# Slot bookkeeping for the PSUM tiles shared by interleaved node-update generators in the GNN layers

A Trainium2 kernel in Tile, reviewed for correctness before it was run.

## The reference

~~~python
import numpy as np
import jax
import jax.numpy as jnp
def _softmax(x, axis=-1):
    return jax.nn.softmax(x, axis=axis)
def _gelu(x):
    return jax.nn.gelu(x, approximate=True)
def _silu(x):
    return jax.nn.silu(x)
def _sigmoid(x):
    return jax.nn.sigmoid(x)
def _layernorm(x, axis=-1, eps=1e-05):
    m = jnp.mean(x, axis=axis, keepdims=True)
    v = jnp.var(x, axis=axis, keepdims=True)
    return (x - m) / jnp.sqrt(v + eps)
def _scatter_add(tgt, idx, src, axis=0):
    return tgt.at[idx].add(src)
def _segment_sum(src, seg, n):
    return jax.ops.segment_sum(src, seg, n)
kernel_name = 'mk_gnn_ffn_d1_gnn_r8_8cf8da'
def setup_inputs(seed: int=0):
    np.random.seed(seed)
    _w = jnp.asarray
    def _rec_inputs():
        import jax
        import jax.numpy as jnp
        _gk = jax.random.key(seed)
        x = -0.0002117 + 1 * jax.random.normal(jax.random.fold_in(_gk, 1), (12500, 256), jnp.float32)
        src = jax.random.randint(jax.random.fold_in(_gk, 2), (200000,), 0, 12500, jnp.int32)
        dst = jnp.minimum((12500 * jax.random.uniform(jax.random.fold_in(_gk, 3), (200000,)) ** 2.0).astype(jnp.int32), 99999)
        _o = jnp.argsort(dst, stable=True)
        src = src[_o]
        dst = dst[_o]
        return (x, src, dst)
    x, src, dst = _rec_inputs()
    def _L0_gnn_setup():
        import jax, jax.numpy as jnp
        import numpy as np
        N_NODES = 12500
        N_EDGES = 200000
        D = 256
        def _sage_layer(x, src, dst, inv_deg, W_self, W_neigh, b):
            agg = jax.ops.segment_sum(x[src], dst, num_segments=N_NODES)
            mean = agg * inv_deg[:, None]
            return x @ W_self + mean @ W_neigh + b
        key = jax.random.key(seed)
        ks = jax.random.split(key, 16)
        inp = {'features': jax.random.normal(ks[0], (N_NODES, D), dtype=jnp.float32), 'src': jax.random.randint(ks[1], (N_EDGES,), 0, N_NODES, dtype=jnp.int32), 'dst': jax.random.randint(ks[2], (N_EDGES,), 0, N_NODES, dtype=jnp.int32)}
        scale = 1.0 / np.sqrt(D)
        for i in range(3):
            inp[f'W{i}_self'] = jax.random.normal(ks[3 + 4 * i], (D, D), dtype=jnp.float32) * scale
            inp[f'W{i}_neigh'] = jax.random.normal(ks[4 + 4 * i], (D, D), dtype=jnp.float32) * scale
            inp[f'b{i}'] = jnp.zeros((D,), dtype=jnp.float32)
        return inp
    _L0_gnn_all = _L0_gnn_setup()
    _L0_gnn_in = {k: v for k, v in _L0_gnn_all.items() if k in ('W0_self', 'W0_neigh', 'b0', 'W1_self', 'W1_neigh', 'b1', 'W2_self', 'W2_neigh', 'b2')}
    del _L0_gnn_all
    def _L0_ffn_setup():
        import jax, jax.numpy as jnp
        import numpy as np
        B, S, D = (8, 512, 256)
        H = 4 * D
        CAPACITY = 0.5
        key = jax.random.key(seed)
        ks = jax.random.split(key, 6)
        x = jax.random.normal(ks[0], (B, S, D), dtype=jnp.float32)
        attention_mask = jnp.zeros((B, 1, 1, S), dtype=jnp.float32)
        wr = jax.random.normal(ks[1], (D, 1), dtype=jnp.float32) * 0.02
        br = jnp.zeros((1,), dtype=jnp.float32)
        w1 = jax.random.normal(ks[2], (D, H), dtype=jnp.float32) * 0.02
        b1 = jnp.zeros((H,), dtype=jnp.float32)
        w2 = jax.random.normal(ks[3], (H, D), dtype=jnp.float32) * 0.02
        b2 = jnp.zeros((D,), dtype=jnp.float32)
        return {'x': x, 'attention_mask': attention_mask, 'wr': wr, 'br': br, 'w1': w1, 'b1': b1, 'w2': w2, 'b2': b2}
    _L0_ffn_all = _L0_ffn_setup()
    _L0_ffn_in = {k: v for k, v in _L0_ffn_all.items() if k in ('attention_mask', 'wr', 'br', 'w1', 'b1', 'w2', 'b2')}
    del _L0_ffn_all
    return {'x': x, 'src': src, 'dst': dst, 'L0_gnn_W0_self': _L0_gnn_in['W0_self'], 'L0_gnn_W0_neigh': _L0_gnn_in['W0_neigh'], 'L0_gnn_b0': _L0_gnn_in['b0'], 'L0_gnn_W1_self': _L0_gnn_in['W1_self'], 'L0_gnn_W1_neigh': _L0_gnn_in['W1_neigh'], 'L0_gnn_b1': _L0_gnn_in['b1'], 'L0_gnn_W2_self': _L0_gnn_in['W2_self'], 'L0_gnn_W2_neigh': _L0_gnn_in['W2_neigh'], 'L0_gnn_b2': _L0_gnn_in['b2'], 'L0_ffn_attention_mask': _L0_ffn_in['attention_mask'], 'L0_ffn_wr': _L0_ffn_in['wr'], 'L0_ffn_br': _L0_ffn_in['br'], 'L0_ffn_w1': _L0_ffn_in['w1'], 'L0_ffn_b1': _L0_ffn_in['b1'], 'L0_ffn_w2': _L0_ffn_in['w2'], 'L0_ffn_b2': _L0_ffn_in['b2']}
def reference(x, src, dst, L0_gnn_W0_self, L0_gnn_W0_neigh, L0_gnn_b0, L0_gnn_W1_self, L0_gnn_W1_neigh, L0_gnn_b1, L0_gnn_W2_self, L0_gnn_W2_neigh, L0_gnn_b2, L0_ffn_attention_mask, L0_ffn_wr, L0_ffn_br, L0_ffn_w1, L0_ffn_b1, L0_ffn_w2, L0_ffn_b2):
    import jax
    import jax.numpy as jnp
    def _L0_gnn_ref(features, src, dst, W0_self, W0_neigh, b0, W1_self, W1_neigh, b1, W2_self, W2_neigh, b2):
        import jax, jax.numpy as jnp
        import numpy as np
        N_NODES = 12500
        N_EDGES = 200000
        D = 256
        def _sage_layer(x, src, dst, inv_deg, W_self, W_neigh, b):
            agg = jax.ops.segment_sum(x[src], dst, num_segments=N_NODES)
            mean = agg * inv_deg[:, None]
            return x @ W_self + mean @ W_neigh + b
        deg = jax.ops.segment_sum(jnp.ones_like(src, dtype=features.dtype), dst, num_segments=N_NODES)
        inv_deg = 1.0 / jnp.maximum(deg, 1.0)
        h = _sage_layer(features, src, dst, inv_deg, W0_self, W0_neigh, b0)
        h = jax.nn.relu(h)
        h = _sage_layer(h, src, dst, inv_deg, W1_self, W1_neigh, b1)
        h = jax.nn.relu(h)
        h = _sage_layer(h, src, dst, inv_deg, W2_self, W2_neigh, b2)
        return h
    def _L0_ffn_ref(x, attention_mask, wr, br, w1, b1, w2, b2):
        import jax, jax.numpy as jnp
        import numpy as np
        B, S, D = (8, 512, 256)
        H = 4 * D
        CAPACITY = 0.5
        b, s, d = x.shape
        weights = (jnp.einsum('bsd,do->bso', x, wr) + br)[..., 0]
        k = max(1, int(CAPACITY * s))
        kk = k - 1 if k > 1 else 1
        _, idx = jax.lax.top_k(weights, k)
        sel_idx = idx[:, :kk]
        sel = jnp.take_along_axis(x, sel_idx[:, :, None], axis=1)
        h = jax.nn.gelu(jnp.einsum('bkd,dh->bkh', sel, w1) + b1)
        y = jnp.einsum('bkh,hd->bkd', h, w2) + b2
        w_sel = jnp.take_along_axis(weights, sel_idx, axis=1)
        y = y * w_sel[..., None]
        batch_idx = jnp.arange(b)[:, None]
        processed = jnp.zeros_like(x).at[batch_idx, sel_idx].set(y)
        return processed + x
    x = x + _L0_gnn_ref(_layernorm(x, axis=-1), src, dst, L0_gnn_W0_self, L0_gnn_W0_neigh, L0_gnn_b0, L0_gnn_W1_self, L0_gnn_W1_neigh, L0_gnn_b1, L0_gnn_W2_self, L0_gnn_W2_neigh, L0_gnn_b2)
    x = x + _L0_ffn_ref(_layernorm(x, axis=-1)[None], L0_ffn_attention_mask, L0_ffn_wr, L0_ffn_br, L0_ffn_w1, L0_ffn_b1, L0_ffn_w2, L0_ffn_b2)[0]
    return x
_drawn_inputs = setup_inputs
def setup_inputs(seed=0):
    import zlib
    import numpy as np
    out = dict(_drawn_inputs(seed))
    spreads = {'L0_gnn_b0': (0.0, 0.1),
     'L0_gnn_b1': (0.0, 0.1),
     'L0_gnn_b2': (0.0, 0.1),
     'L0_ffn_b1': (0.0, 0.8),
     'L0_ffn_b2': (0.0, 0.8)}
    factors = {'L0_ffn_wr': 3.464, 'L0_ffn_w1': 7.937, 'L0_ffn_w2': 7.428}
    for name, (base, spread) in spreads.items():
        noise = np.random.default_rng([zlib.crc32(name.encode()), seed]).standard_normal(out[name].shape)
        drawn = base * np.exp(spread * noise) if base else spread * noise
        out[name] = jnp.asarray(drawn.astype(out[name].dtype))
    for name, factor in factors.items():
        out[name] = (out[name] * factor).astype(out[name].dtype)
    return out
~~~

## The kernel before

This version deadlocked:

~~~text
DeadlockException: Deadlock detected!
Tile tp_9245 (needed by I-9246, InstMatmult from kernel.py::892) is waiting for a slot of tag 'tp' (without tag= or offset=, a tile's tag is its name) of pool 'fpp' (bufs=1); all of that tag's slots are held by tp_9188.
Tile gr_9479 (needed by I-9483, InstDMACopy from kernel.py::573) is waiting for a slot of tag 'gr' (without tag= or offset=, a tile's tag is its name) of pool 'fs' (bufs=4); all of that tag's slots are held by gr_9120, gr_9207, gr_9302, gr_9381.
If the tiles on a line above must be live at the same time, raise bufs= for their tag or give some of them another tag.
  line 1302, in kernel: with tile.TileContext(nc) as tc:
~~~

Parts that the change does not touch are left out, as marked.

~~~python
import math
from contextlib import ExitStack
import numpy as np
import concourse.bass as bass
from concourse import mybir
from concourse.bass import ds
F32 = mybir.dt.float32
F16 = mybir.dt.float16
I32 = mybir.dt.int32
AF = mybir.ActivationFunctionType
OP = mybir.AluOpType
AX = mybir.AxisListType
PSUM = bass.MemoryType.PSUM
DRAM = bass.MemoryType.DRAM
DVE = mybir.EngineType.DVE
N = 12500
D = 256
E = 200000
NT = 98
NP = NT * 128
BLK = 256
NB = (N + BLK - 1) // BLK
G = 4
GE = 128 * G
NG = (E + GE - 1) // GE
NCH = NG * G
EF = E // 128
W = 128
SPAN = 3 * BLK
H = 1024
KK = N // 2 - 1
NS = (KK + 127) // 128
S0 = 1024.0
LAG = 2
BULK0 = 560e3
MIX = 0.7
SCRATCH = 50432
TH = 5
ZW = 257
DD = (1792, 3072, 3072)
DA = max(DD)
SUB = 64
NSUB = DA // SUB
HG = 7
QD = DD[0] // 128
def bcols(b):
    return min(BLK, N - BLK * b)
def trows(t):
# ... lines 49 to 78 left out
PLAN, QC = count_plan()
NSL = 128 * QC
C_ID, C_QA, C_J, C_LIM = 0, 128, 128 + QC + QD + 1, 128 + 2 * QC + QD + 1
C_N = C_LIM + QC
F_TRI, F_TS, F_IOTA, F_P, F_SL = 0, 128, 256, 384, 385
F_PAD = F_SL + NS
F_N = F_PAD + NT
# ... lines 86 to 109 left out
class Gnn:
    def __init__(self, tc, x, src, dst, Wm, b, wr, br, w1, b1, w2, b2, cst, cstf, ep, aw, out, force_slow=False):
        self.tc, self.nc = tc, tc.nc
        self.x, self.src, self.dst, self.Wm, self.b = x, src, dst, Wm, b
# ... lines 114 to 116 left out
    def build(self):
        tc = self.tc
        with ExitStack() as ctx:
            self.cp = ctx.enter_context(tc.tile_pool(name="const", bufs=1))
            self.dram = ctx.enter_context(tc.tile_pool(name="dram", bufs=1, space=DRAM))
            dbg = getattr(self, "dbg", {})
            def d(shape, dt, name):
                return dbg[name] if name in dbg else self.dram.tile(shape, dt, name=name)
# ... lines 125 to 133 left out
            with tc.tile_pool(name="big", bufs=1) as bp, tc.manual_schedule():
                self.R = bp.tile([128, NT, 512], F16, name="R")
# ... lines 136 to 143 left out
            with tc.tile_pool(name="late", bufs=1) as self.lp, tc.manual_schedule():
                self.select()
                self.ffn()
    def c(self, shape, dt, name):
        return self.cp.tile(shape, dt, name=name)
# ... lines 149 to 190 left out
    def pow2(self, s, si, b, n, top, pool):
        nc = self.nc
        e = pool.tile([128, 8], I32, name="p2e")
        P = b.shape[0]
        nc.vector.tensor_scalar(e[:P, :n], b.bitcast(I32), 0x7F800000, None, op0=OP.bitwise_and)
        f = pool.tile([128, 8], F32, name="p2f")
        nc.vector.tensor_copy(f[:P, :n], e[:P, :n])
        t = pool.tile([128, 8], F32, name="p2t")
        nc.vector.tensor_scalar(t[:P, :n], f[:P, :n], -1.0, float((253 + top) << 23), op0=OP.mult, op1=OP.add)
        nc.vector.tensor_copy(s.bitcast(I32), t[:P, :n])
        u = pool.tile([128, 8], F32, name="p2u")
# ... lines 202 to 208 left out
    def weights(self, wp, pp):
# ... lines 210 to 231 left out
        mx = wp.tile([128, 8], F32, name="mx")
        st = wp.tile([128, 8], F32, name="st")
# ... lines 234 to 242 left out
        for l in range(2):
            for s in range(2):
                ps = pp.tile([128, 512], F32, name="dn")
# ... lines 246 to 255 left out
        ps = pp.tile([128, 512], F32, name="dn")
        nc.tensor.matmul(ps[:, :8], self.ones32, st, start=True, stop=True)
        nc.tensor.transpose(ps[:5, 128:256], mx[:, :5], self.id32)
        q = wp.tile([128, 8], F32, name="q")
        nc.scalar.activation(q, ps[:, :8], AF.Sqrt)
        nc.scalar.activation(q[:, :4], q[:, :4], AF.Sqrt)
        m5 = wp.tile([8, 1], F32, name="m5")
        nc.vector.tensor_reduce(m5[:5], ps[:5, 128:256], AX.X, OP.max)
        d5 = wp.tile([8, 8], F32, name="d5")
        nc.vector.tensor_scalar(d5[:5, :5], self.k[:5, :5], m5[:5], None, op0=OP.mult)
        yield 1500
        ps = pp.tile([128, 512], F32, name="dn")
        nc.tensor.matmul(ps[:, :5], self.ones32[:5], d5[:5, :5], start=True, stop=True)
        B = wp.tile([128, 8], F32, name="B")
        v = nc.vector
        u = wp.tile([128, 2], F32, name="u")
# ... lines 272 to 277 left out
        v.tensor_copy(B[:, 3:8], ps[:, :5])
        v.tensor_scalar(B, B, 2.0 ** -60, 2.0 ** 60, op0=OP.max, op1=OP.min)
        self.pow2(self.S, self.SI, B, 8, 15, wp)
        S, SI, cs = self.S, self.SI, self.cs
# ... lines 282 to 304 left out
    def index_prep(self, wp, pp):
        nc, v = self.nc, self.nc.vector
        viol = self.viol
        br = wp.tile([1, NG], F32, name="br")
        bi = wp.tile([1, NG], I32, name="bi")
        nc.sync.dma_start(bi[:, 0:NG - 1], self.dst[0:GE * (NG - 1)].rearrange("(o g e) -> o g e", o=1, e=GE)[:, :, 0])
        nc.sync.dma_start(bi[:, NG - 1:NG], self.dst[GE * (NG - 1):GE * (NG - 1) + 1].rearrange("(o g) -> o g", o=1))
        epr = wp.tile([1, NG], F32, name="epr")
        nc.sync.dma_start(epr, self.ep)
        ld = []
        for a, nm, pad in ((self.dst, "d", NP - 1), (self.src, "s", 0)):
# ... lines 316 to 319 left out
            nc.sync.dma_start(t[EF - 1536:EF - 1535, 12, 0:64], a[EF * 128:E].rearrange("(p e) -> p e", p=1))
            ld.append(t)
        nx = self.rtile([128, 13, 128], I32)
        v.memset(nx[:, 12, :], NP - 1)
# ... lines 324 to 327 left out
        ps = pp.tile([128, 512], F32, name="tr")
        nc.tensor.matmul(ps[:, :NG], self.ones32[0:1], br, start=True, stop=True)
        bb = wp.tile([128, NG], F32, name="bb")
# ... lines 331 to 340 left out
        for j, out in ((1, self.srcT), (0, dT)):
            for q in range(4):
                ps = pp.tile([128, 512], F32, name="tr")
# ... lines 344 to 358 left out
        of = wp.tile([1, NG], F32, name="of")
        v.tensor_tensor(of, br, epr, op=OP.subtract)
        v.tensor_scalar(self.off, of, 0.0, float(SPAN - W), op0=OP.max, op1=OP.min)
        yield
        r = wp.tile([128, 4], F32, name="rr")
        v.memset(r, 0.0)
        v.tensor_reduce(r[96:128, 0:1], rel.rearrange("p (g j) -> p g j", j=G)[96:128, :, G - 1], AX.X, OP.max)
        v.tensor_copy(r[0:64, 1:2], rel[0:64, EF:EF + 1])
        v.tensor_reduce(r[0:1, 2:3], of, AX.X, OP.max)
        v.tensor_reduce(r[0:1, 3:4], of, AX.X, OP.min)
        yield
# ... lines 370 to 376 left out
        v.tensor_scalar(viol[:, 3:4], r[:, 3:4], 0.0, None, op0=OP.is_lt)
        for i, (g, d, op) in enumerate([(first_group(x), x - 0.5, OP.is_gt) for x in set(DD)] + [(last_group(DA), DA - 0.5, OP.is_lt)]):
            if op == OP.is_gt and g == 0:
                continue
            v.tensor_scalar(viol[:, 4 + i:5 + i], bb[:, g:g + 1], d, None, op0=op)
        v.scalar_tensor_tensor(f[0], ld[0], 0.0, nx, op0=OP.add, op1=OP.is_gt, accum_out=viol[:, 8:9])
        yield
    def queries(self, wp, pp, bb):
        nc, v = self.nc, self.nc.vector
        nq = QC + QD + 1
        one = wp.tile([128, 512], F32, name="one")
        v.memset(one, 1.0)
        jk = wp.tile([128, 512], F32, name="qj")
        c1 = wp.tile([128, nq], F32, name="qc1")
        qa = self.k[:, C_QA:C_QA + nq]
        gi = wp.tile([128, nq], I32, name="qgi")
        drow = self.dst[0:GE * (NG - 1)].rearrange("(g e) -> g e", e=GE)
        c2 = wp.tile([128, nq], F32, name="qc2")
        rows = {}
        def coarse(q0, q1):
            for q in range(q0, q1):
                v.scalar_tensor_tensor(jk[:, :NG], bb, qa[:, q:q + 1], one[:, :NG], op0=OP.is_lt, op1=OP.mult, accum_out=c1[:, q:q + 1])
            v.tensor_scalar(c1[:, q0:q1], c1[:, q0:q1], -1.0, 0.0, op0=OP.add, op1=OP.max)
            v.tensor_scalar(gi[:, q0:q1], c1[:, q0:q1], float(NG - 2), None, op0=OP.min)
        def fetch(q):
            rows[q] = wp.tile([128, 512], I32, name="qr", bufs=4)
# ... lines 403 to 409 left out
        for q in range(nq + 3):
# ... lines 411 to 416 left out
            if q == QC + 3:
                v.scalar_tensor_tensor(c2[:, :QC], c1[:, :QC], float(GE), c2[:, :QC], op0=OP.mult, op1=OP.add)
                v.tensor_tensor(c2[:, :QC], c2[:, :QC], self.k[:, C_J:C_J + QC], op=OP.add)
                si = wp.tile([128, QC], I32, name="qsi")
                v.tensor_scalar(si, c2[:, :QC], 0.0, float(E - 132), op0=OP.max, op1=OP.min)
        self.crs = self.rv(0, [128, QC, 128], I32)
        self.crd = self.rv(QC * 512, [128, QC, 132], I32)
# ... lines 424 to 430 left out
        dg = wp.tile([128, QD], F32, name="dg")
        v.tensor_tensor(dg, c2[:, QC + 1:nq], c2[:, QC:nq - 1], op=OP.subtract)
        v.tensor_scalar(dg, dg, 1.0, None, op0=OP.max)
        v.reciprocal(dg, dg)
        nc.sync.dma_start(self.INV[0:1, 0:DD[0]].rearrange("o (p j) -> (o p) j", j=QD), dg)
        vl = wp.tile([128, QC], F32, name="qvl")
        v.tensor_tensor(vl, self.crd[:, :, 128], self.k[:, C_LIM:C_LIM + QC], op=OP.is_lt)
        v.tensor_reduce(self.viol[:, 9:10], vl, AX.X, OP.max)
        yield
    def newton(self, r, sd, var, wp, P, scale):
        v = self.nc.vector
        n = r.shape[1]
        a = wp.tile([128, 4], F32, name="rs_a")
        v.reciprocal(a[:P, :n], sd)
        t = wp.tile([128, 4], F32, name="rs_t")
# ... lines 446 to 461 left out
    def phase0(self):
        nc, v = self.nc, self.nc.vector
        NX = (N + 511) // 512
        with self.tc.tile_pool(name="p0", bufs=1) as wp, self.tc.tile_pool(name="p0x", bufs=4) as xp, \
                self.tc.tile_pool(name="p0p", bufs=3, space=PSUM) as pp:
            zr = wp.tile([128, ZW], F32, name="zr")
# ... lines 468 to 473 left out
            def load(b):
                xs[b] = xp.tile([128, 4, 256], F32, name="xt", bufs=6)
# ... lines 476 to 479 left out
            def parts(b):
                n = min(512, N - 512 * b)
                nt = (n + 127) // 128
                return ((0, nt, 128),) if n % 128 == 0 else ((0, nt - 1, 128), (nt - 1, nt, n % 128))
            def stats(b):
                mv = xp.tile([128, 4, 2], F32, name="mv")
                mvs[b] = mv
                sd = xp.tile([128, 4], F32, name="sd")
                for t0, t1, p in parts(b):
                    for t in range(t0, t1):
                        bn = xp.tile([128, 6], F32, name="bn")
# ... lines 491 to 494 left out
            def newton(b):
                r = xp.tile([128, 4], F32, name="r")
                m = xp.tile([128, 4], F32, name="m")
# ... lines 498 to 502 left out
            def norm(b):
                r, m = rr.pop(b)
                rt = rts[b] = xp.tile([128, 4, 512], F16, name="rt")
# ... lines 506 to 510 left out
            def low(b):
                rt, xt = rts.pop(b), xs.pop(b)
                for t0, t1, p in parts(b):
                    for t in range(t0, t1):
                        eng = nc.gpsimd if t % 2 else v
                        eng.tensor_tensor(rt[:p, t, 256:512], xt[:p, t, :], rt[:p, t, 0:256], op=OP.subtract)
                self.rows_store(self.T[0], 512 * b, min(512, N - 512 * b), rt)
            for b in range(NX + 2):
# ... lines 519 to 526 left out
                if 1 <= b <= NX:
                    norm(b - 1)
                next(prep, None)
                next(prep, None)
            for _ in prep:
                pass
    def fast(self):
        nc, v = self.nc, self.nc.vector
        with self.tc.tile_pool(name="fs", bufs=2) as self.fp, self.tc.tile_pool(name="fpp", bufs=2, space=PSUM) as self.pp:
            self.alt = 0
            self.wgen = self.weights(self.fp, self.pp)
            self.stored = set()
            self.now = 0
            self.built = 0
            bulk = chain(self.wgen, self.first_bulk())
            for l in range(3):
                nxt = self.dense(l + 1) if l < 2 else None
                self.layer(l, bulk, nxt)
                bulk = nxt
            s = self.fp.tile([128, 1], F32, name="vs")
            v.tensor_reduce(s, self.viol, AX.X, OP.add)
            ps = self.pp.tile([128, 512], F32, name="dn")
            nc.tensor.matmul(ps[0:1, 0:1], s, self.ones32[:, 0:1], start=True, stop=True)
            v.tensor_scalar(self.bad, ps[0:1, 0:1], -1.0 if self.force_slow else 0.0, None, op0=OP.is_gt)
    def layer(self, l, bulk, nxt):
        nc, v = self.nc, self.nc.vector
        fp, pp = self.fp, self.pp
        planes = 3 if l == 0 else 2
        g0 = first_group(DD[l])
        b0 = DD[l] // BLK
        last = {}
        for g in range(g0, NG):
            last[epoch_of(g)] = g
        S, rows, regs, acc, sums = {}, {}, {}, {}, {}
        self.fill = fill = []
        self.hold = False
        total = 297e3 * DD[l] / 1792 if l else BULK0
        share = total / (0.96 * (NG - g0))
        def nch(g):
            return min(G, (E - g * GE + 127) // 128)
        def front(g):
            t = fp.tile([128, G, 512], F16, name="gr", bufs=4)
            s = fp.tile([128, W, G], F16, name="oh", bufs=3)
# ... lines 570 to 576 left out
        def back(g):
            t, s = rows.pop(g), S.pop(g)
            ps = pp.tile([128, 3, W], F32, name="gw")
            k = nch(g)
            for f in range(2):
                for j in range(k):
                    for h in range(2):
                        c = 256 * h + 128 * f
                        nc.tensor.matmul(ps[:, f, :], t[:, j, c:c + 128], s[:, :, j],
                                         start=(j == 0 and h == 0), stop=(j == k - 1 and h == 1))
            if l == 0:
                for j in range(k):
                    nc.tensor.matmul(ps[:, 2, :], self.ones16, s[:, :, j], start=(j == 0), stop=(j == k - 1))
            sums[g] = ps
        def add(g):
            ps = sums.pop(g)
            e = epoch_of(g)
            if e not in acc:
                while any(u.n < (3 if l == 0 else 2) and u.key < max(acc) for u in fill if u.key is not None):
                    self.step(False, True)
                a = fp.tile([128, 3, SPAN], F32, name="acc")
                if acc:
                    p = max(acc)
                    n = SPAN - BLK * (e - p)
                    v.tensor_copy(a[:, :planes, 0:n], acc[p][:, :planes, SPAN - n:SPAN])
                    nc.scalar.activation(a[:, :planes, n:SPAN], self.zero.unsqueeze(2).to_broadcast((128, planes, SPAN - n)), AF.Copy)
                else:
                    v.memset(a[:, :planes, :], 0.0)
                acc[e] = a
            a = acc[e]
            o = regs.pop(g)
            v.tensor_tensor(a[:, :planes, ds(o, W)], a[:, :planes, ds(o, W)], ps[:, :planes, :], op=OP.add)
            if g == last[e]:
                ee = min([x for x in last if x > e], default=NB)
                for b in range(max(e, b0), ee):
                    o = BLK * (b - e)
                    fill.append(Steps(self.update(l, b, [a[:, i, o:o + bcols(b)] for i in range(planes)]), e))
        spent = 0.0
        for q, g in enumerate(range(g0, NG + LAG + 1)):
            if g < NG:
                front(g)
            p = g - LAG
            if p - 1 >= g0:
                if p - 1 not in regs:
                    k = min(4, NG - p + 1)
                    _, vs = nc.values_load_multi_w_load_instructions(
                        self.off[0:1, p - 1:p - 1 + k], engines=[DVE], min_val=0, max_val=SPAN - W,
                        skip_runtime_bounds_check_because="clamped to the range when it is worked out")
                    for i, r in enumerate(vs):
                        regs[p - 1 + i] = r
# ... lines 627 to 629 left out
            for i in range(4):
                self.now += 1040
                self.step(self.hold)
                while spent < share * (q + (i + 1) / 4):
                    c = next(bulk, None)
                    if c is None:
                        break
                    spent += c
        while True:
            for c in bulk:
                pass
            if not fill:
                break
            self.now += 500 if nxt is None else 900
            self.step(False)
            if nxt is not None:
                next(nxt)
        for c in bulk:
            pass
    def step(self, started, drain=False):
        for _ in self.wgen if self.fill else ():
            pass
        act = [u for u in self.fill[:2] if (u.n or not started) and (u.t <= self.now or drain)]
        if act:
            u = min(act, key=lambda u: u.t)
            r = u.step()
            if r is None:
                self.fill.remove(u)
            else:
                u.t = self.now + r
    def first_bulk(self):
        dense = self.dense_thirds()
        done = 0.0
        for c in self.counts():
            yield c
            done += MIX * c
            while done > 0:
                d = next(dense, None)
                if d is None:
                    done = 0
                    break
# ... lines 671 to 675 left out
    def counts(self):
# ... lines 677 to 679 left out
        F = 4 * NSL
# ... lines 681 to 690 left out
        V = [rv(o + 1568 * i, [128, 784], F16) for i in range(4)]
        o += 4 * 1568
        L = [rv(o + 1024 * i, [128, 128, 4], F16) for i in range(4)]
# ... lines 694 to 705 left out
        for q in range(0, QC, 4):
            n = 128 * min(4, QC - q)
            x = slice(128 * q, 128 * q + n)
            for t, out in ((t1, i3), (t2, None)):
                ps = pp.tile([128, 512], F32, name="dn")
                for i in range(0, n, 128):
                    nc.tensor.transpose(ps[:, i:i + 128], t[:, 128 * q + i:128 * q + i + 128], self.id32)
                yield 1000
                if out is not None:
                    nc.scalar.activation(out[:, x], ps[:, :n], AF.Copy)
                else:
                    v.tensor_tensor(t2[:, x], ps[:, :n], ar[:, x], op=OP.subtract)
        v.tensor_scalar(i1, i3, 127, None, op0=OP.bitwise_and)
# ... lines 719 to 741 left out
        for n, (s, w, c, bt, end) in enumerate(todo):
# ... lines 743 to 746 left out
            for j, (a, jj, cc) in enumerate(bt):
                o = (a - SUB * s) % 4
                if jj == 0 and o == 0:
                    ps = pp.tile([128, 98, 4], F32, name="bw")
                nc.tensor.matmul(ps[:, :, o:o + w], L[n % 4][:, :, j], vn[:, :, j], start=(jj == 0), stop=(jj == cc - 1))
                if jj == cc - 1 and o + w == 4:
                    x = a + w - 4 - SUB * s
                    nc.scalar.activation(sg[:, :, x:x + 4], ps, AF.Copy)
# ... lines 755 to 758 left out
    def dense_thirds(self):
        nc, v = self.nc, self.nc.vector
        fp, pp = self.fp, self.pp
        R = self.rv(0, [128, TH * HG, 512], F16)
        part = self.rv(TH * HG * 1024, [128, 2, DD[0]], F32)
        blocks = [(c, min(512, DD[0] - c)) for c in range(0, DD[0], 512)]
        thirds = [range(j, min(j + TH, NT // HG)) for j in range(0, NT // HG, TH)]
        todo = [(t, i, j) for t in range(len(thirds)) for i in range(len(blocks)) for j in thirds[t]]
        at = {}
        def load(q):
# ... lines 769 to 774 left out
            a = fp.tile([128, 8, HG, SUB], F16, name="at")
# ... lines 776 to 779 left out
        for q, (t, i, j) in enumerate(todo):
            c, n = blocks[i]
            for x in (q, q + 1):
                if x < len(todo) and x not in at:
                    while SUB * self.built < sum(blocks[todo[x][1]]):
                        yield 1e9
                    load(x)
            if j == thirds[t][0]:
                ps = [pp.tile([128, 512], F32, name="dn") for _ in range(2)]
            a = at.pop(q)
            for hh in range(HG):
                h = HG * (j - thirds[t][0]) + hh
                for f in range(2):
                    for x in range(2):
                        k = 256 * x + 128 * f
                        nc.tensor.matmul(ps[f][:, :n], R[:, h, k:k + 128], a[:, :n // SUB, hh, :],
                                         start=(h == 0 and x == 0), stop=(j == thirds[t][-1] and hh == HG - 1 and x == 1))
                yield 4 * n / 2.4
            if j == thirds[t][-1]:
                for f in range(2):
                    d = part[:, f, c:c + n]
                    if t == 0:
                        nc.scalar.activation(d, ps[f][:, :n], AF.Copy)
                    else:
                        v.tensor_tensor(d, d, ps[f][:, :n], op=OP.add)
                yield 0
                if t == len(thirds) - 1:
                    for o in range(c, c + n, BLK):
                        self.fill.append(Steps(self.update(0, o // BLK, [part[:, f, o:o + BLK] for f in range(2)]), None))
    def dense(self, l):
        nc, v = self.nc, self.nc.vector
        fp, pp = self.fp, self.pp
# ... lines 812 to 815 left out
        def load(q):
# ... lines 817 to 821 left out
            t = fp.tile([128, 8, HG, SUB], F16, name="at")
# ... lines 823 to 825 left out
        def stored(j):
            return l == 0 or all((l, b) in self.stored for b in range(128 * HG * j // BLK, min(NB, (128 * HG * (j + 1) - 1) // BLK + 1)))
        while not stored(0):
            yield 0
        load(0)
        ps = None
        for q, (i, j) in enumerate(todo):
            if q + 1 < len(todo):
                while i == 0 and not stored(min(nj - 1, j + 1)):
                    yield 0
                load(q + 1)
            c, n = blocks[i]
            if j == 0:
                ps = [pp.tile([128, 512], F32, name="dn") for _ in range(2)]
# ... lines 840 to 842 left out
            for hh in range(HG):
                h = HG * j + hh
                for f in range(2):
                    for x in range(2):
                        k = 256 * x + 128 * f
                        nc.tensor.matmul(ps[f][:, :n], self.R[:, h, k:k + 128], t[:, :n // SUB, hh, :],
                                         start=(h == 0 and x == 0), stop=(h == NT - 1 and x == 1))
                yield 4 * n / 2.4
            if j == nj - 1:
                while any(u.n for u in self.fill):
                    self.step(True, True)
                self.hold = False
                us = [Steps(self.update(l, (c + o) // BLK, [p[:, o:o + BLK] for p in ps]), None) for o in range(0, n, BLK)]
                for _ in range(2):
                    for u in us:
                        u.step()
                self.fill[0:0] = us
                yield 0
    def own_rows(self, l, b, hs):
        nc = self.nc
        n = bcols(b)
        if l > 0:
            nc.sync.dma_start(hs[:, :, :n], self.HT[l][b][:, :, :n])
            return
        rt = self.fp.tile([128, 2, 512], F16, name="rt")
        self.rows_load(rt, self.T[0], BLK * b, n)
        yield
        ps = self.pp.tile([128, 4, BLK], F16, name="tp", bufs=1)
        for t in range((n + 127) // 128):
            p = min(128, n - 128 * t)
            for q in range(4):
                nc.tensor.transpose(ps[:, q, 128 * t:128 * t + p], rt[:p, t, 128 * q:128 * q + 128], self.id16[:p, :p])
        yield
        nc.scalar.activation(hs[:, :, :n], ps[:, :, :n], AF.Copy)
        yield
    def update(self, l, b, sums):
        nc, v = self.nc, self.nc.vector
        fp, pp = self.fp, self.pp
        n = bcols(b)
        nt = (n + 127) // 128
        iv = fp.tile([128, BLK], F32, name="iv")
        if len(sums) == 3 and b >= NB - 2:
            v.tensor_scalar(iv[:, :n], sums[2], 1.0, None, op0=OP.max)
            v.reciprocal(iv[:, :n], iv[:, :n])
            nc.scalar.dma_start(self.INV[0:1, BLK * b:BLK * b + n], iv[0:1, :n])
        elif len(sums) == 3:
            pi = pp.tile([128, 4], F32, name="tp", bufs=1)
            for t in range(nt):
                p = min(128, n - 128 * t)
                nc.tensor.matmul(pi[:p, t:t + 1], sums[2][0:1, 128 * t:128 * t + p], self.ones32[0:1, 0:1], start=True, stop=True)
            yield 1500
            ic = fp.tile([128, 2], F32, name="ic")
            for t in range(nt):
                p = min(128, n - 128 * t)
                v.tensor_scalar(ic[:p, t:t + 1], pi[:p, t:t + 1], 1.0, None, op0=OP.max)
                v.reciprocal(ic[:p, t:t + 1], ic[:p, t:t + 1])
                nc.scalar.dma_start(self.INV[0:1, BLK * b + 128 * t:BLK * b + 128 * t + p].rearrange("o (p j) -> (o p) j", j=1), ic[:p, t:t + 1])
        if len(sums) == 2 or b < NB - 2:
            nc.sync.dma_start(iv[:, :n], self.INV[0:1, BLK * b:BLK * b + n].to_broadcast((128, n)))
        hs = fp.tile([128, 4, BLK], F16, name="hs")
        own = self.own_rows(l, b, hs)
        next(own, None)
        if l == 2:
            xt = fp.tile([128, 2, 256], F32, name="y")
            self.rows_load(xt, self.x, BLK * b, n)
        yield 6000 if len(sums) == 3 else 3500
        m = fp.tile([128, 2, BLK], F32, name="m", tag="m")
        for f in range(2):
            v.tensor_tensor(m[:, f, :n], sums[f], iv[:, :n], op=OP.mult)
        yield 1500
        mm = fp.tile([128, 4, BLK], F16, name="mm")
        nc.scalar.activation(mm[:, 0:2, :n], m[:, :, :n], AF.Copy)
        next(own, None)
        yield 1500
        v.tensor_tensor(mm[:, 2:4, :n], m[:, :, :n], mm[:, 0:2, :n], op=OP.subtract)
        for _ in own:
            pass
        yield 2000
        passes = [(s, f, wh, oh) for s in range(2) for f in range(2) for wh, oh in ((0, 0), (0, 1), (1, 0))]
        ps = pp.tile([128, 2, BLK], F32, name="up", bufs=1) if l == 0 else pp.tile([128, 2, BLK], F32, name="bw")
        op = (hs, mm)
        if l == 2:
            yield from self.final(b, n, nt, xt, op, passes, ps)
# ... lines 926 to 931 left out
        y = fp.tile([128, 2, BLK], F32, name="y")
        hn = fp.tile([128, 4, BLK], F16, name="hn", tag="hn")
        for o in range(2):
            nc.scalar.activation(y[:, o, :n], ps[:, o, :n], AF.Relu, scale=self.cs[:, l:l + 1], bias=self.bs[l][:, o:o + 1])
        nc.scalar.activation(hn[:, 0:2, :n], y[:, :, :n], AF.Copy)
        yield 2000
        v.tensor_tensor(hn[:, 2:4, :n], y[:, :, :n], hn[:, 0:2, :n], op=OP.subtract)
        yield 1500
        nc.scalar.dma_start(self.HT[l + 1][b][:, :, :n], hn[:, :, :n])
        self.alt += 1
        pt = pp.tile([128, 2, 512], F16, name="tp" if l == 0 or self.alt % 2 else "up", bufs=1)
        for t in range(nt):
            p = min(128, n - 128 * t)
            for q in range(4):
                nc.tensor.transpose(pt[:p, t, 128 * q:128 * q + 128], hn[:, q, 128 * t:128 * t + p], self.id16)
        yield 1500
        rt = fp.tile([128, 2, 512], F16, name="rt")
        if n == BLK:
            nc.scalar.activation(rt, pt, AF.Copy)
        else:
            for t in range(nt):
                p = min(128, n - 128 * t)
                nc.scalar.activation(rt[:p, t, :], pt[:p, t, :], AF.Copy)
        self.rows_store(self.T[l + 1], BLK * b, n, rt)
        self.stored.add((l + 1, b))
    def final(self, b, n, nt, xt, op, passes, ps):
        nc, v, fp = self.nc, self.nc.vector, self.fp
        rz = fp.tile([128, 2, ZW], F32, name="rz", tag="hn")
        mv = fp.tile([128, 2, 2], F32, name="mv")
        sd = fp.tile([128, 2], F32, name="sd")
# ... lines 962 to 970 left out
        yield 1500
        for t0, t1, p in (((0, nt, 128),) if n % 128 == 0 else ((0, nt - 1, 128), (nt - 1, nt, n % 128))):
            o = slice(t0, t1)
            yield from self.ffn_input(xt[:p, o, :], rz[:p, o, :], mv[:p, o, :], sd[:p, o], self.wall[:p, 2 * b + t0:2 * b + t1], p)
        self.rows_store(self.ZT, BLK * b, n, rz, ZW)
        self.rows_store(self.out, BLK * b, n, xt, 256)
    def residual(self, xt, ps, mv, sd, p):
# ... lines 978 to 980 left out
        bn = fp.tile([128, 6], F32, name="bn")
# ... lines 982 to 984 left out
    def ffn_input(self, xt, rz, mv, sd, wc, p):
        nc, v, fp = self.nc, self.nc.vector, self.fp
        k = xt.shape[1]
        r = fp.tile([128, 2], F32, name="fr")
        m = fp.tile([128, 2], F32, name="fm")
# ... lines 990 to 992 left out
        z = fp.tile([128, 2, 256], F32, name="z", tag="m")
# ... lines 994 to 998 left out
        jk = fp.tile([128, 256], F32, name="jk")
# ... lines 1000 to 1006 left out
    def slow(self):
        nc, v, tc = self.nc, self.nc.vector, self.tc
        with tc.tile_pool(name="sw", bufs=1) as wp, tc.tile_pool(name="swp", bufs=1, space=PSUM) as pp:
            self.fp = wp
            dT = wp.tile([128, NCH], F32, name="sdT")
            nc.sync.dma_start(dT, self.DTT)
            z = wp.tile([128, 257], F32, name="sz")
# ... lines 1014 to 1022 left out
    def slow_chunk(self, l, c, dT, wp, pp):
        nc, v = self.nc, self.nc.vector
        ix = wp.tile([128, 2], I32, name="six")
        dc = wp.tile([128, 1], F32, name="sdc")
# ... lines 1027 to 1029 left out
        t = wp.tile([128, 512], F16, name="st")
        nc.gpsimd.indirect_dma_start(out=t, out_offset=None, in_=self.T[l],
                                     in_offset=bass.IndirectOffsetOnAxis(ap=ix[:, 0:1], axis=0))
        a = wp.tile([128, 257], F32, name="sa")
        nc.gpsimd.indirect_dma_start(out=a, out_offset=None, in_=self.AGG,
                                     in_offset=bass.IndirectOffsetOnAxis(ap=ix[:, 1:2], axis=0))
        db = wp.tile([128, 128], F32, name="sdb")
        v.tensor_scalar(db, self.ones32, dc, None, op0=OP.mult)
        pt = pp.tile([128, 128], F32, name="spt")
        nc.tensor.transpose(pt, db, self.id32)
        eq = wp.tile([128, 128], F32, name="seq")
        v.tensor_scalar(eq, pt, dc, None, op0=OP.is_equal)
        r = wp.tile([128, 257], F32, name="sr")
        v.memset(r[:, 256:257], 1.0)
        v.tensor_tensor(r[:, 0:256], t[:, 0:256], t[:, 256:512], op=OP.add)
        ps = pp.tile([128, 512], F32, name="sps")
# ... lines 1046 to 1049 left out
    def slow_update(self, l, row, col, p, wp, pp):
        nc, v = self.nc, self.nc.vector
        a = wp.tile([128, 257], F32, name="ua")
        nc.sync.dma_start(a[:p], self.AGG[ds(row, p), :])
        hm = wp.tile([128, 2, 512], F16, name="uh")
        nc.sync.dma_start(hm[:p, 0, :], self.T[l][ds(row, p), :])
        v.tensor_scalar(a[:p, 256:257], a[:p, 256:257], 1.0, None, op0=OP.max)
        v.reciprocal(a[:p, 256:257], a[:p, 256:257])
        v.tensor_scalar(a[:p, 0:256], a[:p, 0:256], a[:p, 256:257], None, op0=OP.mult)
        v.tensor_copy(hm[:p, 1, 0:256], a[:p, 0:256])
        v.tensor_tensor(hm[:p, 1, 256:512], a[:p, 0:256], hm[:p, 1, 0:256], op=OP.subtract)
        tr = wp.tile([128, 2, 4, 128], F16, name="utr")
        for s in range(2):
            pt = pp.tile([128, 4, 128], F16, name="upt")
            for q in range(4):
                nc.tensor.transpose(pt[:, q, :p], hm[:p, s, 128 * q:128 * q + 128], self.id16[:p, :p])
            v.tensor_copy(tr[:, s, :, :p], pt[:, :, :p])
        ps = pp.tile([128, 512], F32, name="sps")
        i = 0
# ... lines 1069 to 1073 left out
        if l < 2:
            b = wp.tile([128, 256], F32, name="ub")
            nc.sync.dma_start(b, self.b[l].rearrange("(o c) -> o c", o=1).to_broadcast((128, 256)))
            v.tensor_scalar(b, b, self.S[:, l:l + 1], None, op0=OP.mult)
            v.scalar_tensor_tensor(b[:p], ps[:p, :256], self.cs[:p, l:l + 1], b[:p], op0=OP.mult, op1=OP.add)
            v.tensor_scalar(b[:p], b[:p], 0.0, None, op0=OP.max)
            o = wp.tile([128, 512], F16, name="uo")
            v.tensor_copy(o[:p, 0:256], b[:p])
# ... lines 1082 to 1084 left out
        xt = wp.tile([128, 1, 256], F32, name="ux")
        nc.sync.dma_start(xt[:p, 0, :], self.x[ds(row, p), :])
        mv = wp.tile([128, 1, 2], F32, name="umv")
        sd = wp.tile([128, 1], F32, name="usd")
        rz = wp.tile([128, 1, ZW], F32, name="urz")
        wc = wp.tile([128, 1], F32, name="uwc")
        self.residual(xt[:p, 0, :], ps[:p, :256], mv[:p, 0, :], sd[:p], p)
        for _ in self.ffn_input(xt[:p], rz[:p], mv[:p], sd[:p], wc[:p], p):
            pass
        v.tensor_copy(self.wall[:p, ds(col, 1)], wc[:p])
        nc.sync.dma_start(self.ZT[ds(row, p), :], rz[:p, 0, :])
        nc.sync.dma_start(self.out[ds(row, p), :], xt[:p, 0, :])
    def select(self):
        nc, v = self.nc, self.nc.vector
        with self.tc.tile_pool(name="sl", bufs=1) as wp, self.tc.tile_pool(name="slp", bufs=1, space=PSUM) as pp:
            def t_(shape, dt, name):
                return wp.tile(shape, dt, name=name)
            self.kf = self.lp.tile([128, F_N], F32, name="kf")
# ... lines 1103 to 1123 left out
            for half in range(2):
                if half:
                    v.tensor_scalar(d, d, -1.0, 1.0, op0=OP.max, op1=OP.min)
                    v.scalar_tensor_tensor(d, d, 131072.0, lo, op0=OP.mult, op1=OP.add)
                for i in range(8):
# ... lines 1129 to 1132 left out
                    ps = pp.tile([128, 4], F32, name="cn", bufs=2)
# ... lines 1134 to 1144 left out
            ps = pp.tile([128, 4], F32, name="cn", bufs=2)
# ... lines 1146 to 1148 left out
            pt = pp.tile([128, 128], F32, name="pt", bufs=2)
            nc.tensor.matmul(pt[:NT, :], eq, self.ones16, start=True, stop=True)
            tb = t_([128, 128], F16, "tb")
            v.tensor_copy(tb[:NT], pt[:NT])
            pr = pp.tile([128, 128], F32, name="pt", bufs=2)
            nc.tensor.matmul(pr[:, :NT], tri, eq, start=True, stop=False)
# ... lines 1155 to 1158 left out
            pt = pp.tile([128, 128], F32, name="pt", bufs=2)
            nc.tensor.matmul(pt[:NT, :], sel, tri, start=True, stop=True)
            self.rank = self.lp.tile([128, 130], F32, name="rank")
            v.tensor_copy(self.rank[:NT, 0:128], pt[:NT])
            tot = t_([128, 1], F16, "tot")
            v.tensor_copy(tot[:NT], self.rank[:NT, 127:128])
            pc = pp.tile([128, 4], F32, name="cn", bufs=2)
# ... lines 1166 to 1168 left out
            self.c1 = self.lp.tile([128, NS], F32, name="c1")
            self.c2 = self.lp.tile([128, NS], F32, name="c2")
            v.tensor_scalar(self.c1[:NT], self.kf[:NT, F_SL:F_SL + NS], -1.0, self.rank[:NT, 128:129], op0=OP.mult, op1=OP.add)
            v.tensor_scalar(self.c2[:NT], self.c1[:NT], self.rank[:NT, 127:128], None, op0=OP.add)
    def ffn(self):
        nc, v = self.nc, self.nc.vector
        with self.tc.tile_pool(name="ff", bufs=2) as wp, self.tc.tile_pool(name="ffp", bufs=2, space=PSUM) as pp:
            one = wp.tile([128, 128], F32, name="one", bufs=1)
            v.memset(one, 1.0)
            nb = (NS + 3) // 4
            self.w1t = wp.tile([128, 2, 2, H], F16, name="w1t", bufs=1)
            nc.sync.dma_start(self.w1t.rearrange("p h k c -> p h (k c)"), self.W1D)
            self.w2t = wp.tile([128, 2, 8, 256], F16, name="w2t", bufs=1)
# ... lines 1182 to 1186 left out
            def lookup_a(s):
                oh = wp.tile([128, 128], F32, name="oh")
# ... lines 1189 to 1192 left out
            def lookup_b(s):
                p = min(128, KK - 128 * s)
                oh = ohs.pop(s)
                ps = pp.tile([128, 512], F32, name="sm")
                nc.tensor.matmul(ps[:, 0:130], oh[:NT], self.rank[:NT], start=True, stop=True)
                a = wp.tile([128, 4], F32, name="a")
                v.scalar_tensor_tensor(a[:, 0:1], self.kf[:, F_P:F_P + 1], 128.0 * s, ps[:, 128:129], op0=OP.add, op1=OP.subtract)
                jk = wp.tile([128, 128], F32, name="jk")
                v.scalar_tensor_tensor(jk, ps[:, 0:128], a[:, 0:1], one, op0=OP.is_le, op1=OP.mult, accum_out=a[:, 1:2])
                ix = wp.tile([128, 1], I32, name="ix", bufs=NS)
# ... lines 1203 to 1205 left out
                if j == 0:
                    zr[i] = wp.tile([128, 4, ZW], F32, name="zr", bufs=4)
                nc.gpsimd.indirect_dma_start(out=zr[i][:p, j, :], out_offset=None, in_=self.ZT,
                                             in_offset=bass.IndirectOffsetOnAxis(ap=ix[:p, 0:1], axis=0))
            def transposed(i, t0):
                n = slots(i)
                if t0 == 0:
                    zt[i] = wp.tile([128, 4, 512], F16, name="zt")
                    hh[i] = wp.tile([128, 2, 8, 512], F16, name="hh")
# ... lines 1215 to 1218 left out
                ps = pp.tile([128, 4, 2, 128], F16, name="tp", bufs=1)
# ... lines 1220 to 1226 left out
            def hidden(i, m):
                n = slots(i)
                ps = pp.tile([128, 512], F32, name="ph")
# ... lines 1230 to 1235 left out
                g = wp.tile([128, 512], F32, name="g", bufs=3)
# ... lines 1237 to 1239 left out
            def down(i, t):
                p = min(128, slots(i) - 128 * t)
                ps = pp.tile([128, 512], F32, name="py")
# ... lines 1243 to 1248 left out
                y = wp.tile([128, 256], F32, name="yo", bufs=6)
# ... lines 1250 to 1258 left out
            for i in range(nb + 1):
                for m in range(8):
                    s = 4 * (i + 2) + m // 2
                    if m % 2 == 0 and s < NS:
                        lookup_a(s)
                    if i < nb:
                        hidden(i, m)
                    if m % 2 and s < NS:
                        lookup_b(s)
                    if m in (4, 6) and i + 1 < nb:
                        transposed(i + 1, m - 4)
                    if m % 2 and i > 0 and 512 * (i - 1) + 128 * (m // 2) < KK:
                        down(i - 1, m // 2)
class Steps:
    def __init__(self, gen, key):
        self.gen, self.key, self.n, self.t = gen, key, 0, 0
    def step(self):
        self.n += 1
        r = next(self.gen, True)
        return None if r is True else (r or 0)
def chain(*gens):
    for g in gens:
        yield from g
def kernel(x, src, dst, L0_gnn_W0_self, L0_gnn_W0_neigh, L0_gnn_b0, L0_gnn_W1_self, L0_gnn_W1_neigh, L0_gnn_b1,
# ... lines 1283 to 1289 left out
    def arg(name, a):
        a = np.ascontiguousarray(a)
        arrays[name] = a
        return nc.dram_tensor(name, a.shape, mybir.dt.from_np(a.dtype), kind="ExternalInput").ap()
# ... lines 1294 to 1300 left out
    out = nc.dram_tensor("out", (N, D), F32, kind="ExternalOutput").ap()
# ... lines 1302 to 1306 left out
~~~

## The change

Two node-block updates run interleaved as generators, and they share two single-buffer PSUM tags, `tp` and `up`. The change adds a trace-time set, `self.busy`, so that a generator yields until the tag is free and gives it back after the last read of its tile. A second set, `self.taken`, records which blocks have consumed their sums and replaces the step counts that guarded the reuse of `acc`. The step timer now always advances, so a waiting generator cannot starve the one it waits for.

~~~diff
--- before.py
+++ after.py
@@ -532,9 +532,9 @@
                 pass
     def fast(self):
         nc, v = self.nc, self.nc.vector
         with self.tc.tile_pool(name="fs", bufs=2) as self.fp, self.tc.tile_pool(name="fpp", bufs=2, space=PSUM) as self.pp:
-            self.alt = 0
+            self.busy, self.taken = set(), set()
             self.wgen = self.weights(self.fp, self.pp)
             self.stored = set()
             self.now = 0
             self.built = 0
@@ -591,9 +591,9 @@
         def add(g):
             ps = sums.pop(g)
             e = epoch_of(g)
             if e not in acc:
-                while any(u.n < (3 if l == 0 else 2) and u.key < max(acc) for u in fill if u.key is not None):
+                while any((l, u.b) not in self.taken and u.key < max(acc) for u in fill if u.key is not None):
                     self.step(False, True)
                 a = fp.tile([128, 3, SPAN], F32, name="acc")
                 if acc:
                     p = max(acc)
@@ -609,9 +609,9 @@
             if g == last[e]:
                 ee = min([x for x in last if x > e], default=NB)
                 for b in range(max(e, b0), ee):
                     o = BLK * (b - e)
-                    fill.append(Steps(self.update(l, b, [a[:, i, o:o + bcols(b)] for i in range(planes)]), e))
+                    fill.append(Steps(self.update(l, b, [a[:, i, o:o + bcols(b)] for i in range(planes)]), b, e))
         spent = 0.0
         for q, g in enumerate(range(g0, NG + LAG + 1)):
             if g < NG:
                 front(g)
@@ -655,9 +655,9 @@
             r = u.step()
             if r is None:
                 self.fill.remove(u)
             else:
-                u.t = self.now + r
+                u.t = max(self.now + r, u.t + 1)
     def first_bulk(self):
         dense = self.dense_thirds()
         done = 0.0
         for c in self.counts():
@@ -804,9 +804,9 @@
                         v.tensor_tensor(d, d, ps[f][:, :n], op=OP.add)
                 yield 0
                 if t == len(thirds) - 1:
                     for o in range(c, c + n, BLK):
-                        self.fill.append(Steps(self.update(0, o // BLK, [part[:, f, o:o + BLK] for f in range(2)]), None))
+                        self.fill.append(Steps(self.update(0, o // BLK, [part[:, f, o:o + BLK] for f in range(2)]), o // BLK, None))
     def dense(self, l):
         nc, v = self.nc, self.nc.vector
         fp, pp = self.fp, self.pp
         nj = NT // HG
@@ -851,9 +851,9 @@
             if j == nj - 1:
                 while any(u.n for u in self.fill):
                     self.step(True, True)
                 self.hold = False
-                us = [Steps(self.update(l, (c + o) // BLK, [p[:, o:o + BLK] for p in ps]), None) for o in range(0, n, BLK)]
+                us = [Steps(self.update(l, (c + o) // BLK, [p[:, o:o + BLK] for p in ps]), (c + o) // BLK, None) for o in range(0, n, BLK)]
                 for _ in range(2):
                     for u in us:
                         u.step()
                 self.fill[0:0] = us
@@ -866,16 +866,19 @@
             return
         rt = self.fp.tile([128, 2, 512], F16, name="rt")
         self.rows_load(rt, self.T[0], BLK * b, n)
         yield
+        while "tp" in self.busy:
+            yield
+        self.busy.add("tp")
         ps = self.pp.tile([128, 4, BLK], F16, name="tp", bufs=1)
         for t in range((n + 127) // 128):
             p = min(128, n - 128 * t)
             for q in range(4):
                 nc.tensor.transpose(ps[:, q, 128 * t:128 * t + p], rt[:p, t, 128 * q:128 * q + 128], self.id16[:p, :p])
         yield
         nc.scalar.activation(hs[:, :, :n], ps[:, :, :n], AF.Copy)
-        yield
+        self.busy.discard("tp")
     def update(self, l, b, sums):
         nc, v = self.nc, self.nc.vector
         fp, pp = self.fp, self.pp
         n = bcols(b)
@@ -885,8 +888,11 @@
             v.tensor_scalar(iv[:, :n], sums[2], 1.0, None, op0=OP.max)
             v.reciprocal(iv[:, :n], iv[:, :n])
             nc.scalar.dma_start(self.INV[0:1, BLK * b:BLK * b + n], iv[0:1, :n])
         elif len(sums) == 3:
+            while "tp" in self.busy:
+                yield
+            self.busy.add("tp")
             pi = pp.tile([128, 4], F32, name="tp", bufs=1)
             for t in range(nt):
                 p = min(128, n - 128 * t)
                 nc.tensor.matmul(pi[:p, t:t + 1], sums[2][0:1, 128 * t:128 * t + p], self.ones32[0:1, 0:1], start=True, stop=True)
@@ -896,8 +902,9 @@
                 p = min(128, n - 128 * t)
                 v.tensor_scalar(ic[:p, t:t + 1], pi[:p, t:t + 1], 1.0, None, op0=OP.max)
                 v.reciprocal(ic[:p, t:t + 1], ic[:p, t:t + 1])
                 nc.scalar.dma_start(self.INV[0:1, BLK * b + 128 * t:BLK * b + 128 * t + p].rearrange("o (p j) -> (o p) j", j=1), ic[:p, t:t + 1])
+            self.busy.discard("tp")
         if len(sums) == 2 or b < NB - 2:
             nc.sync.dma_start(iv[:, :n], self.INV[0:1, BLK * b:BLK * b + n].to_broadcast((128, n)))
         hs = fp.tile([128, 4, BLK], F16, name="hs")
         own = self.own_rows(l, b, hs)
@@ -908,19 +915,25 @@
         yield 6000 if len(sums) == 3 else 3500
         m = fp.tile([128, 2, BLK], F32, name="m", tag="m")
         for f in range(2):
             v.tensor_tensor(m[:, f, :n], sums[f], iv[:, :n], op=OP.mult)
+        self.taken.add((l, b))
         yield 1500
         mm = fp.tile([128, 4, BLK], F16, name="mm")
         nc.scalar.activation(mm[:, 0:2, :n], m[:, :, :n], AF.Copy)
-        next(own, None)
+        for _ in own:
+            yield
         yield 1500
         v.tensor_tensor(mm[:, 2:4, :n], m[:, :, :n], mm[:, 0:2, :n], op=OP.subtract)
-        for _ in own:
-            pass
         yield 2000
         passes = [(s, f, wh, oh) for s in range(2) for f in range(2) for wh, oh in ((0, 0), (0, 1), (1, 0))]
-        ps = pp.tile([128, 2, BLK], F32, name="up", bufs=1) if l == 0 else pp.tile([128, 2, BLK], F32, name="bw")
+        if l == 0:
+            while "up" in self.busy:
+                yield
+            self.busy.add("up")
+            ps = pp.tile([128, 2, BLK], F32, name="up", bufs=1)
+        else:
+            ps = pp.tile([128, 2, BLK], F32, name="bw")
         op = (hs, mm)
         if l == 2:
             yield from self.final(b, n, nt, xt, op, passes, ps)
             return
@@ -932,15 +945,20 @@
         y = fp.tile([128, 2, BLK], F32, name="y")
         hn = fp.tile([128, 4, BLK], F16, name="hn", tag="hn")
         for o in range(2):
             nc.scalar.activation(y[:, o, :n], ps[:, o, :n], AF.Relu, scale=self.cs[:, l:l + 1], bias=self.bs[l][:, o:o + 1])
+        self.busy.discard("up" if l == 0 else None)
         nc.scalar.activation(hn[:, 0:2, :n], y[:, :, :n], AF.Copy)
         yield 2000
         v.tensor_tensor(hn[:, 2:4, :n], y[:, :, :n], hn[:, 0:2, :n], op=OP.subtract)
         yield 1500
         nc.scalar.dma_start(self.HT[l + 1][b][:, :, :n], hn[:, :, :n])
-        self.alt += 1
-        pt = pp.tile([128, 2, 512], F16, name="tp" if l == 0 or self.alt % 2 else "up", bufs=1)
+        tags = ("tp",) if l == 0 else ("tp", "up")
+        while self.busy.issuperset(tags):
+            yield
+        tag = [t for t in tags if t not in self.busy][0]
+        self.busy.add(tag)
+        pt = pp.tile([128, 2, 512], F16, name=tag, bufs=1)
         for t in range(nt):
             p = min(128, n - 128 * t)
             for q in range(4):
                 nc.tensor.transpose(pt[:p, t, 128 * q:128 * q + 128], hn[:, q, 128 * t:128 * t + p], self.id16)
@@ -951,8 +969,9 @@
         else:
             for t in range(nt):
                 p = min(128, n - 128 * t)
                 nc.scalar.activation(rt[:p, t, :], pt[:p, t, :], AF.Copy)
+        self.busy.discard(tag)
         self.rows_store(self.T[l + 1], BLK * b, n, rt)
         self.stored.add((l + 1, b))
     def final(self, b, n, nt, xt, op, passes, ps):
         nc, v, fp = self.nc, self.nc.vector, self.fp
@@ -1269,10 +1288,10 @@
                         transposed(i + 1, m - 4)
                     if m % 2 and i > 0 and 512 * (i - 1) + 128 * (m // 2) < KK:
                         down(i - 1, m // 2)
 class Steps:
-    def __init__(self, gen, key):
-        self.gen, self.key, self.n, self.t = gen, key, 0, 0
+    def __init__(self, gen, b, key):
+        self.gen, self.b, self.key, self.n, self.t = gen, b, key, 0, 0
     def step(self):
         self.n += 1
         r = next(self.gen, True)
         return None if r is True else (r or 0)
~~~

## The check

The check is the build for the chip, then a run in the instruction-level simulator with its race detector on. The run must end, and the outputs must be finite and agree with the reference within bounds. The ways it can end:

A. it passes
B. a data race: two accesses to the same memory (SBUF, PSUM or DRAM) that nothing orders, a PSUM bank conflict among them
C. a semaphore race: a wait that different increments can meet, or an increment or clear that is not ordered with a wait and can change what the wait sees
D. deadlock or hang: instructions wait on each other for ever, whether the build finds the cycle, the simulator stops, or the run times out
E. NaN or inf turns up in an output or on the way
F. wrong values: finite, but they differ from the reference by more than the check allows
G. a read of memory that was never written or still holds another tile's data, or an access out of bounds
H. the build refuses the kernel: no space, an operand or instruction that the hardware rules do not allow, or a check of the builder such as low-precision accumulation
I. the chip stops the program with an error

## The review, before the run

The old failure was a trace-order fault. A `tp` tile lived across a `yield`, and the other unit's `tp` matmul was emitted before the first tile's last read. In straight-line code such as `fast()`, if every tile's first write follows, in code order, enough last uses of its tag, no slot cycle can exist. So each tag is counted in code order.

**`tp` (1 bank).** There are three users.
- `pi`: add, matmuls, `yield 1500`, reads into `ic`, then `self.busy.discard("tp")`.
- `own_rows`: add, transposes, `yield`, copy to `hs`, discard.
- `pt`: add, transposes, `yield 1500`, copies to `rt`, `self.busy.discard(tag)`.

Each discard follows the last read. No other visible code allocates `tp` in pool `fpp`.

**`up` (1 bank).** Layer 0 holds it from allocation until both Relu activations, then discards it. Layer 1 uses it only through `tags = ("tp", "up")`. Layer 2 returns through `final` before that point.

**Hold and wait.** `own` is exhausted, and has released `tp`, before `up` is requested. `up` is discarded before `pt` asks for `tp`. `pi` releases before `own` starts. No unit holds one tag while waiting for another.

**Endless spinning at trace time.** A bare `yield` gives r = 0, so `u.t = max(self.now + r, u.t + 1)` moves the waiter forward even when drain freezes `now`. A holder at `now + 1500` becomes the minimum after about 1500 turns. The holder is always started and within `fill[:2]`: units start only there or, as `us`, by the two forced steps just before they are put in front, and `self.fill[0:0] = us` comes after all started units are drained. Hence `step(True, True)` can always reach it.

**Two-buffer tags with two units in flight.**
- `iv`, `hs`, `mm`, `ic`, `y` (shared with `xt`), `hn` (shared with `rz`) and `m` (shared with `z`): at most one live tile per unit, so at most 2.
- `rt`: the own-rows tile dies at its transposes. The final one is written and stored with no yield between, so at most 2.
- `bw`: one per unit in layers 1 and 2. In layer 0 only `counts` uses it.
- `dn`: `dense` holds both. The two forced steps on `us` reach the multiply by `iv`: with two sums and l > 0, no busy loop lies before it. Both are free before the next block.
- PSUM total: dn 2 + gw 2 + bw 2 + tp 1 + up 1 = 8 banks, each tile at most 2 KiB.

**`acc` (2 slots).** A new epoch waits until every unit with `u.key < max(acc)` is in `taken`. The entry is added after both `m` multiplies, and `sums[2]` was read earlier. The older slot therefore has no later reader. At a layer's start `fill` is empty, so `max(acc)` on an empty dict is never evaluated.

**`gr`, `oh`.** With LAG = 2, at most three groups are live against 4 and 3 slots. The `gr` wait in the old message fits gathers queued behind the stuck PE stream.

**Layer boundary.** `dense(l+1)` cannot finish its first block until every block is in `stored`, which is the last statement of `update`. Layer 0 and layer 1 units therefore never mix in `fill`.

**Data.** `hs` is complete before the passes, because `for _ in own: yield` ends first. The last block has n = 212 (128 + 84), and reads stop at `:n` or `:p`. `pi` runs only for b < NB - 2, so its rows are full. Its two columns are single start/stop matmuls: per the Trainium skill's PSUM page, a start clears bits and leaves data. INV, HT and T are DRAM tiles whose order the framework tracks. The arithmetic is unchanged.

**Call sites.** The visible `Steps(...)` calls all pass `b`, and no visible code still reads `self.alt`.

Least trust goes to the elided matmul passes in `update` and `final`, and to layers 1 and 2 generally. The old build stopped early in layer 0, so their two-unit interleaving and everything after scheduling may never have been exercised in this form.

A 0.67, B 0.05, C 0.01, D 0.12, E 0.02, F 0.06, G 0.03, H 0.03, I 0.01

Forecast: A.

## The result

The version passed the check.

## Why

**The earlier version decides what was at stake.** Its message names `tp_9245`, needed by a matmul at `kernel.py::892`. By the first diff hunk of `update`, which starts at line 885, line 892 is the `pi` matmul of a layer-0 update. The single `tp` slot was held by `tp_9188`.

In code order, the holder has the lower tile number, and the waiter's matmul follows it. In the old code all three users of `tp` (`pi`, the tile in `own_rows`, `pt`) had a yield between writing and reading. The other unit could therefore emit its `tp` write inside that gap, before the holder's last read. The matmul waited for the slot, and the read that would free it came later in code. The four held `gr` tiles fit a PE stream stopped at that matmul. The message does not say which user made `tp_9188`.

**`tp` and `up` now.** Every visible allocation of the two tags in `fpp` follows a loop that yields while `self.busy` holds the tag (for `pt`, while it holds all of `tags`), and an `add`. Every `discard` follows the last read: after the `ic` loop, after `nc.scalar.activation(hs[:, :, :n], ps[:, :, :n], AF.Copy)`, after the Relu pair, and after the copies to `rt`. A tile's first write thus follows the previous tile's last read in code order. Moving a discard ahead of its yield would bring the old pattern back (not run). The conditional `self.busy.discard("up" if l == 0 else None)` also matters. In layer 1 an unconditional discard could release an `up` that the other unit holds for its `pt` (not run).

**Waiting at trace time.** While `add` or `dense` drains, `self.now` stands still and a bare yield returns 0. The line `u.t = max(self.now + r, u.t + 1)` lets a waiter overtake the holder's 1500 in time. With the old line, `min(act, key=lambda u: u.t)` could pick the waiter for ever (not run).

No visible path holds one tag while asking for another. `own` is exhausted before `up` is requested, and `up` is released before `pt` asks.

**`acc`.** The old guard counted steps, `u.n < (3 if l == 0 else 2)`. A waiting unit now raises `n` without reading its sums, so in layer 0 that count could have opened the guard too early. A new `acc` could then have been written, in code order, ahead of the old slot's `m` multiply (not run). `self.taken.add((l, b))` stands directly after the multiplies, and `sums[2]` is read before them.

**Numbers.** The operations and their operands are unchanged. `hs` is complete before the passes because `for _ in own:` ends first.

**What is not settled.** The pass shows that the build found no cycle and that the outputs stayed within bounds. It does not show how often each waiting loop was entered, whether layer 1 ever took both tags at once, or whether the slow path ran. No run leaves out one part of the change, so which of its parts were needed rests on reading.

## On a chip

Nothing shown ran on a chip. The Trainium skill's PSUM page says the hardware does not arbitrate between engines that meet in one bank and quadrant but raises an error, so there the reuse of `tp` and `up` rests on the waits that the framework derives from these accesses. The simulator pass also says nothing of how much time the extra yields cost.

## The review in hindsight

The forecast was right. The step that decided it was to list the three users of `tp` and the uses of `up`, and to match each `discard` with the last read of its tile. The second was to ask whether the new loops end while `now` is frozen, which "moves the waiter forward even when drain freezes `now`" answers from one line. It also checked that a holder always lies within `fill[:2]`.

The `dn` count has a gap. It says "`dense` holds both" and speaks of `dense` alone, but `counts` also keeps a `dn` tile over its `yield 1000`, while `dense_thirds` takes two and runs interleaved with it. What seems to keep them apart is `while SUB * self.built < sum(blocks[todo[x][1]]):` with its `yield 1e9`. `built` starts at 0, and the line that raises it is left out. This code is unchanged and the version passed, so the gap did the forecast no harm.

The review explains why the `taken` guard is safe. It does not say that the old step count could have become wrong in layer 0 once bare yields raise `u.n`.

## What to carry to other kernels

When interleaved generators share a single-buffer tag, find every yield between a tile's first write and its last read, and check that no other generator can emit a write to that tag there. When waiting loops are added to such generators, check two more things: that the picker of the next generator always reaches the holder, and that no guard still takes the number of steps as a measure of work done.
